# A change to a kernel

A Trainium2 kernel in Tile for eight cores. Each change is traced through the code before it is run; then its result is given, and at the end why.

## The inputs

From the reference program:

~~~python
kernel_name = 'mk_adj_resnorm_d1_adj_1024_871dae'
_drawn_inputs = setup_float32
def setup_float32(seed: int = 0):
    np.random.seed(seed)
    _w = jnp.asarray
    def _rec_inputs():
        import jax
        import jax.numpy as jnp
        _gk = jax.random.key(0)
        x = -0.0002928 + 1 * jax.random.normal(jax.random.fold_in(_gk, 1), (4096, 1024), jnp.float32)
        _a = jax.random.bernoulli(jax.random.fold_in(_gk, 2), 0.00195312, (4096, 4096))
        _af = _a.astype(jnp.float32)
        adj = _af
        return x, adj
    x, adj = _rec_inputs()
    def _L0_gnn_setup():
        import jax, jax.numpy as jnp
        import numpy as np
        N = 4096
        D_IN = 1024
        H = 16
        DH = D_IN // H
        ALPHA = 0.2
        MASK_VAL = -65500.0
        key = jax.random.key(0)
        ks = jax.random.split(key, 7)
        x = jax.random.normal(ks[0], (N, D_IN), dtype=jnp.float32)
        adj = jax.random.randint(ks[1], (N, N), 0, 2).astype(jnp.float32)
        s = 1.0 / np.sqrt(D_IN)
        W_seq = jax.random.normal(ks[2], (D_IN, D_IN), dtype=jnp.float32) * s
        a1 = jax.random.normal(ks[3], (DH,), dtype=jnp.float32) / np.sqrt(DH)
        a2 = jax.random.normal(ks[4], (DH,), dtype=jnp.float32) / np.sqrt(DH)
        W_out = jax.random.normal(ks[5], (D_IN, D_IN), dtype=jnp.float32) * s
        b_out = jax.random.normal(ks[6], (D_IN,), dtype=jnp.float32) * 0.01
        return {'x': x, 'adj': adj, 'W_seq': W_seq, 'a1': a1, 'a2': a2, 'W_out': W_out, 'b_out': b_out}
    _L0_gnn_all = _L0_gnn_setup()
    _L0_gnn_in = {k: v for k, v in _L0_gnn_all.items() if k in ('W_seq', 'a1', 'a2', 'W_out', 'b_out', )}
    del _L0_gnn_all
    return {
        "x": x,
        "adj": adj,
        "L0_gnn_W_seq": _L0_gnn_in["W_seq"],
        "L0_gnn_a1": _L0_gnn_in["a1"],
        "L0_gnn_a2": _L0_gnn_in["a2"],
        "L0_gnn_W_out": _L0_gnn_in["W_out"],
        "L0_gnn_b_out": _L0_gnn_in["b_out"],
    }
def setup_float32(seed=0):
    import zlib
    import numpy as np
    out = dict(_drawn_inputs(seed))
    spreads = {}
    factors = {'L0_gnn_b_out': 6.668}
    for name, (base, spread) in spreads.items():
        noise = np.random.default_rng([zlib.crc32(name.encode()), seed]).standard_normal(out[name].shape)
        drawn = base * np.exp(spread * noise) if base else spread * noise
        out[name] = jnp.asarray(drawn.astype(out[name].dtype))
    for name, factor in factors.items():
        out[name] = (out[name] * factor).astype(out[name].dtype)
    return out
def setup_inputs():
    return {k: jnp.asarray(v).astype(jnp.bfloat16) for k, v in setup_float32(0).items()}
~~~

## The kernel

This version passes the check below.

~~~python
from collections import deque
import concourse.bass as bass
from concourse import mybir
from concourse.masks import make_identity
from concourse.replica_groups import get_cc_xor_peer_info
ALU = mybir.AluOpType
ACTF = mybir.ActivationFunctionType
AX = mybir.AxisListType
BF = mybir.dt.bfloat16
F32 = mybir.dt.float32
F16 = mybir.dt.float16
U32 = mybir.dt.uint32
U16 = mybir.dt.uint16
N, D, H, DH = 4096, 1024, 16, 64
RT = 4
ET = 9
K = 32
F = D + 2 * H
ALPHA = 0.2
GROUPS = [list(range(8))]
def input_shard_spec():
    r = ("core_a", "core_b", "hbm")
    return {"x": (r, None), "adj": (r, None)}
def _rank0_route(arm):
    rank = arm.logical % 8
    peer = get_cc_xor_peer_info(arm.logical, rank, node_id_4=arm.node_id_4)
    route = dict(pid=peer.peer_pid, routing_id=peer.peer_routing_id, dma_engine_mask=peer.peer_dma_mask)
    return rank, route
def _arrivals_at_rank0():
    return sum(bin(get_cc_xor_peer_info(r, r, node_id_4=0).peer_dma_mask).count("1") for r in range(8))
def kernel(tc, ins, outs):
    nc = tc.nc
    x, adj = ins["x"], ins["adj"]
    w_seq, w_out = ins["L0_gnn_W_seq"], ins["L0_gnn_W_out"]
    a1, a2, b_out = ins["L0_gnn_a1"], ins["L0_gnn_a2"], ins["L0_gnn_b_out"]
    out = outs[0]
    table = nc.dram_tensor("seq_table", [8, 512, F], U16)
    table_rows = table[:, :, :].flatten().rearrange("(a b) -> a b", b=F)
    lands = [nc.dram_tensor(f"land{t}", [8, 128, D], BF) for t in range(RT)]
    on0 = nc.sync.partition_id() == 0
    ET_ = mybir.EngineType
    ordered = {ET_.PE, ET_.Activation, ET_.DVE, ET_.Pool}
    with (
        tc.sbuf_pool(name="const", bufs=1) as cp,
        tc.sbuf_pool(name="work", bufs=1) as wp,
        tc.psum_pool(name="big", bufs=3) as pb,
        tc.psum_pool(name="small", bufs=2) as ps,
        tc.manual_schedule(engines=ordered),
    ):
        nc.scalar.preload_act_table_set("natural_log_exp_and_others")
        xt = [cp.tile([128, D], BF, name=f"x{t}") for t in range(RT)]
        wseq = wp.tile([128, 8, D], BF, name="wseq", tag="b16", bufs=2)
        WT = wp.tile([128, 8, 8, 128], BF, name="WT", tag="b16", bufs=2)
        ad = [wp.tile([128, N], BF, name=f"ad{t}", tag="b8", bufs=10) for t in range(RT)]
        wv = w_seq[:, :].rearrange("(k p) n -> p k n", p=128)
        def load_x(t):
            nc.sync.dma_start(out=xt[t][:], in_=x[t * 128:(t + 1) * 128, :])
        def load_adj(t):
            nc.sync.dma_start(out=ad[t][:], in_=adj[t * 128:(t + 1) * 128, :])
        acol = cp.tile([128, 2], BF, name="acol")
        load_adj(0)
        load_x(0)
        for q in range(4):
            nc.sync.dma_start(out=wseq[:, 2 * q:2 * q + 2, :], in_=wv[:, 2 * q:2 * q + 2, :])
            if q == 0:
                for i, av in enumerate((a1, a2)):
                    for hh in range(2):
                        nc.sync.dma_start(out=acol[hh * DH:(hh + 1) * DH, i:i + 1], in_=av[:].unsqueeze(1))
        for t in range(1, RT):
            load_x(t)
        for t in range(1, RT):
            load_adj(t)
        bo = cp.tile([2, D], BF, name="bo")
        nc.vector.memset(bo[:], 1.0)
        nc.scalar.dma_start(out=bo[0:1, :], in_=b_out[:].unsqueeze(0))
        ident = cp.tile([128, 128], BF, name="ident")
        make_identity(nc, ident[:])
        ablk = cp.tile([128, 2, 2], BF, name="ablk")
        nc.vector.memset(ablk[:], 0.0)
        seg_iota = cp.tile([128, 256], BF, name="seg_iota")
        nc.gpsimd.iota(seg_iota[:], [[1, 256]], base=1, channel_multiplier=0, allow_small_or_imprecise_dtypes=True)
        seg_base = cp.tile([128, 16, 8], F32, name="seg_base")
        nc.gpsimd.iota(seg_base[:], [[256, 16], [0, 8]], base=0, channel_multiplier=0, allow_small_or_imprecise_dtypes=True)
        upper = cp.tile([128, 128], BF, name="upper")
        nc.gpsimd.memset(upper[:], 1.0)
        nc.gpsimd.affine_select(out=upper[:], in_=upper[:], compare_op=ALU.is_gt, fill=0.0, base=0, pattern=[[1, 128]], channel_multiplier=-1)
        iota_e = cp.tile([128, ET * 128], F16, name="iota_e")
        nc.gpsimd.iota(iota_e[:], [[1, ET * 128]], base=0, channel_multiplier=0, allow_small_or_imprecise_dtypes=True)
        iota_k = cp.tile([128, K], F32, name="iota_k")
        nc.gpsimd.iota(iota_k[:], [[1, K]], base=0, channel_multiplier=0, allow_small_or_imprecise_dtypes=True)
        epos = cp.tile([128, ET], F32, name="epos")
        nc.gpsimd.iota(epos[:], [[128, ET]], base=0, channel_multiplier=1, allow_small_or_imprecise_dtypes=True)
        ones_r = cp.tile([2, 128], BF, name="ones_r")
        nc.vector.memset(ones_r[:], 1.0)
        ones32 = cp.tile([32, 128], F32, name="ones32")
        nc.vector.memset(ones32[:], 1.0)
        identf = cp.tile([128, 128], F32, name="identf")
        nc.vector.tensor_copy(identf[:], ident[:])
        V = cp.tile([128, RT, K + 1 + H], F32, name="V")
        mine = cp.tile([128, RT, F], U16, name="mine")
        s2v = mine[:, :, D:F].bitcast(F32)
        s2own = cp.tile([128, RT, H], F32, name="s2own")
        s2all = cp.tile([128, 8, RT, H], F32, name="s2all")
        wa = cp.tile([128, 8, 2, 8, 2], BF, name="wa")
        wout = wp.tile([128, 8, D], BF, name="wout", tag="b16", bufs=2)
        xT = [None] * RT
        def x_transpose(t):
            pt = ps.tile([128, 8, 128], BF, name="sm")
            for k in range(8):
                nc.tensor.transpose(pt[:, k, :], xt[t][:, k * 128:(k + 1) * 128], ident[:])
            xT[t] = wp.tile([128, 8, 128], BF, name=f"xT{t}")
            nc.scalar.copy(xT[t][:], pt[:])
        def fold_scores(fill):
            pwa = ps.tile([128, 8, 8, 2, 2], F32, name="sm")
            for g in range(4):
                pt = pb.tile([128, 2, 8, 128], BF, name="mm")
                for kk in range(2):
                    for c in range(8):
                        nc.tensor.transpose(pt[:, kk, c, :], wseq[:, 2 * g + kk, c * 128:(c + 1) * 128], ident[:])
                nc.scalar.copy(WT[:, 2 * g, :, :], pt[:, 0, :, :])
                nc.scalar.copy(WT[:, 2 * g + 1, :, :], pt[:, 1, :, :])
                if g:
                    fold_mm(pwa, g - 1)
            project_seq(0)
            fold_mm(pwa, 3)
            for q in range(2):
                nc.vector.tensor_copy(wa[:, :, q, :, :], pwa[:, :, :, q, :])
        def fold_mm(pwa, g):
            for k in (2 * g, 2 * g + 1):
                for c in range(8):
                    nc.tensor.matmul(pwa[:, k, c, :, :].rearrange("p a b -> p (a b)"), WT[:, k, c, :], ablk[:].rearrange("p a b -> p (a b)"), start=True, stop=True)
        def project_seq(t):
            sq = pb.tile([128, D], F32, name="mm")
            for k in range(8):
                for hf in range(2):
                    nc.tensor.matmul(sq[:, hf * 512:(hf + 1) * 512], xT[t][:, k, :], wseq[:, k, hf * 512:(hf + 1) * 512], start=(k == 0), stop=(k == 7))
            dst = mine[:, t, 0:D].bitcast(BF)
            nc.scalar.copy(dst.rearrange("p (d h) -> p h d", h=H), sq[:].rearrange("p (h d) -> p h d", h=H))
        def project_scores(t):
            sp = ps.tile([128, 2, H], F32, name="sm")
            for k in range(8):
                nc.tensor.matmul(sp[:].rearrange("p a b -> p (a b)"), xT[t][:, k, :], wa[:, k, :, :, :].rearrange("p q c b -> p (q c b)"), start=(k == 0), stop=(k == 7))
            nc.scalar.copy(s2v[:, t, :], sp[:, 1, :])
            nc.scalar.copy(s2own[:, t, :], sp[:, 1, :])
            nc.scalar.copy(V[:, t, K + 1:], sp[:, 0, :])
        st = [dict() for _ in range(RT)]
        s1e = [cp.tile([128, ET, H], F32, name=f"s1e{t}") for t in range(RT)]
        jidx = [cp.tile([128, ET], U32, name=f"ji{t}") for t in range(RT)]
        onehot = [cp.tile([128, ET, 128], BF, name=f"oh{t}") for t in range(RT)]
        def encode(t, eng, lo=0, hi=16):
            e3 = ad[t][:].rearrange("p (s c) -> p s c", s=16)[:, lo:hi, :]
            eng.tensor_tensor(e3, e3, seg_iota[:].unsqueeze(1).to_broadcast([128, hi - lo, 256]), ALU.mult)
        def segment(t, s):
            if s == 0:
                st[t]["sl"] = wp.tile([128, 16, 8], F32, name="sl", bufs=2)
            nc.vector.max(st[t]["sl"][:, s, :], ad[t][:, s * 256:(s + 1) * 256])
        def slots(t):
            sl = st[t]["sl"]
            mk = wp.tile([128, 16, 8], F32, name="mk", bufs=2)
            deg = wp.tile([128, 1], F32, name="deg", bufs=2)
            degb = wp.tile([128, 1], BF, name="degb", bufs=2)
            half = wp.tile([128, 1], F32, name="half", bufs=2)
            nc.vector.tensor_scalar(mk[:], sl[:], 0.0, None, ALU.is_gt)
            yield 1
            nc.vector.tensor_reduce(deg[:], mk[:].rearrange("p a b -> p (a b)"), AX.X, ALU.add)
            nc.vector.tensor_tensor(mk[:], mk[:], seg_base[:], ALU.mult)
            nc.vector.tensor_copy(degb[:], deg[:])
            nc.vector.tensor_tensor(sl[:], sl[:], mk[:], ALU.add)
            nc.vector.tensor_scalar(half[:], deg[:], 0.5, -0.5, ALU.mult, ALU.add)
            st[t].update(degb=degb, half=half)
            yield 1
            cur = sl[:].rearrange("p a b -> p (a b)")
            for r in range(K // 8):
                nc.vector.max(V[:, t, 8 * r:8 * r + 8], cur)
                yield 1
                if r < K // 8 - 1:
                    nx = wp.tile([128, 128], F32, name="nx", bufs=2)
                    nc.vector.match_replace(nx[:], V[:, t, 8 * r:8 * r + 8], cur, 0.0)
                    cur = nx[:]
                    yield 1
        def ranges(t):
            half = st[t]["half"]
            po = ps.tile([128, 512], F32, name="sm")
            nc.tensor.matmul(po[:, 0:1], upper[:], st[t]["degb"][:], start=True, stop=True)
            yield 1
            nmid = wp.tile([128, 1], F32, name="nmid", bufs=2)
            nc.vector.scalar_tensor_tensor(nmid[:], po[:, 0:1], -1.0, half[:], ALU.mult, ALU.subtract)
            nc.vector.tensor_copy(V[:, t, K:K + 1], po[:, 0:1])
            dist = wp.tile([128, ET * 128], F16, name="dist", bufs=2)
            nc.scalar.activation(dist[:], iota_e[:], ACTF.Abs, bias=nmid[:])
            vh = wp.tile([128, 2, K + 1 + H], BF, name="vh", bufs=2)
            yield 1
            nc.vector.tensor_copy(vh[:, 0, :], V[:, t, :])
            yield 1
            nc.vector.tensor_tensor(vh[:, 1, :], V[:, t, :], vh[:, 0, :], ALU.subtract)
            yield 3
            OT = wp.tile([128, ET, 128], BF, name="OT", bufs=2)
            nc.vector.tensor_scalar(OT[:].rearrange("p a b -> p (a b)"), dist[:], half[:], None, ALU.is_le)
            st[t].update(OT=OT, vh=vh)
        def spread(t):
            OT, vh = st[t]["OT"], st[t]["vh"]
            ev = ps.tile([128, ET, K + 1 + H], F32, name="sm")
            for e in range(ET):
                for q in range(2):
                    nc.tensor.matmul(ev[:, e, :], OT[:, e, :], vh[:, q, :], start=(q == 0), stop=(q == 1))
            pt = pb.tile([128, 2048], BF, name="mm")
            for e in range(ET):
                nc.tensor.transpose(pt[:, e * 128:(e + 1) * 128], OT[:, e, :], ident[:])
            nc.scalar.copy(s1e[t][:], ev[:, :, K + 1:])
            nc.scalar.copy(onehot[t][:].rearrange("p a b -> p (a b)"), pt[:, 0:ET * 128])
            st[t]["ev"] = ev
            yield 5
        def pick(t):
            ev = st[t]["ev"]
            ke = wp.tile([128, ET], F32, name="ke", bufs=2)
            nc.vector.tensor_tensor(ke[:], epos[:], ev[:, :, K], ALU.subtract)
            yield 1
            sel = wp.tile([128, ET, K], F32, name="sel", bufs=2)
            nc.vector.tensor_tensor(sel[:], iota_k[:].unsqueeze(1).to_broadcast([128, ET, K]), ke[:].unsqueeze(2).to_broadcast([128, ET, K]), ALU.is_equal)
            yield 1
            nc.vector.tensor_tensor(sel[:], sel[:], ev[:, :, 0:K], ALU.mult)
            yield 1
            jf = wp.tile([128, ET], F32, name="jf", bufs=2)
            nc.vector.tensor_reduce(jf[:], sel[:], AX.X, ALU.add)
            yield 1
            nc.vector.tensor_scalar(jidx[t][:], jf[:], 1.0, 0.0, ALU.subtract, ALU.max)
        mbc = cp.tile([128, 2 * H], F32, name="mbc")
        def score_range():
            mm2 = wp.tile([128, 2, H], F32, name="mm2")
            s2r = s2all[:].rearrange("p r t h -> p h (r t)")
            nc.vector.tensor_reduce(mm2[:, 1, :], s2r, AX.X, ALU.min)
            nc.vector.tensor_reduce(mm2[:, 0, :], s2r, AX.X, ALU.max)
            nc.vector.tensor_scalar(mm2[:, 1, :], mm2[:, 1, :], -1.0, None, ALU.mult)
            pm = ps.tile([32, 128], F32, name="sm")
            nc.tensor.transpose(pm[:], mm2[:].rearrange("p a b -> p (a b)"), identf[:])
            yield 3
            mx = wp.tile([32, 1], F32, name="mx")
            nc.vector.tensor_reduce(mx[:], pm[:], AX.X, ALU.max)
            yield 1
            dg = wp.tile([32, 32], F32, name="dg")
            nc.vector.tensor_scalar(dg[:], identf[0:32, 0:32], mx[:], None, ALU.mult)
            pm2 = ps.tile([128, 32], F32, name="sm")
            nc.tensor.matmul(pm2[:], ones32[:], dg[:], start=True, stop=True)
            yield 3
            nc.vector.tensor_copy(mbc[:], pm2[:])
        CH = 3
        def gathers(t):
            gs = []
            for c in range(ET // CH):
                G = wp.tile([128, CH, F], U16, name="G", tag="b8", bufs=10)
                for q in range(CH):
                    e = CH * c + q
                    nc.gpsimd.indirect_dma_start(G[:, q, :], None, table_rows, bass.IndirectOffsetOnAxis(ap=jidx[t][:, e:e + 1], axis=0), bounds_check=N - 1, oob_is_err=False)
                gs.append(G)
            st[t]["gs"] = gs
        def weigh(t):
            u = wp.tile([128, ET, H], F32, name="u", bufs=2)
            lm = wp.tile([128, ET, H], F32, name="lm", bufs=2)
            nc.vector.tensor_tensor(lm[:], s1e[t][:], mbc[:, 0:H].unsqueeze(1).to_broadcast([128, ET, H]), ALU.add)
            nc.vector.scalar_tensor_tensor(lm[:], lm[:], ALPHA, lm[:], ALU.mult, ALU.max)
            w = wp.tile([128, ET, H], BF, name="w", bufs=3)
            for c, G in enumerate(st[t]["gs"]):
                sl = slice(CH * c, CH * c + CH)
                nc.vector.tensor_tensor(u[:, sl, :], G[:, :, D:F].bitcast(F32), s1e[t][:, sl, :], ALU.add)
            nc.vector.scalar_tensor_tensor(u[:], u[:], ALPHA, u[:], ALU.mult, ALU.max)
            nc.vector.tensor_tensor(u[:], u[:], lm[:], ALU.subtract)
            nc.scalar.activation(w[:], u[:], ACTF.Exp)
            st[t]["w"] = w
        def attend(t, c):
            if c == 0:
                st[t]["acc"] = pb.tile([128, D], F32, name="mm")
                st[t]["den"] = ps.tile([128, H], F32, name="sm")
            acc, den, w, G = st[t]["acc"], st[t]["den"], st[t]["w"], st[t]["gs"][c]
            for q in range(CH):
                e = CH * c + q
                gv = G[:, q, 0:D].bitcast(BF).rearrange("p (d h) -> p d h", h=H)
                nc.vector.tensor_tensor(gv, gv, w[:, e, :].unsqueeze(1).to_broadcast([128, DH, H]), ALU.mult)
                for hf in range(2):
                    nc.tensor.matmul(acc[:, hf * 512:(hf + 1) * 512], onehot[t][:, e, :], G[:, q, hf * 512:(hf + 1) * 512].bitcast(BF), start=(e == 0), stop=(e == ET - 1))
                nc.tensor.matmul(den[:], onehot[t][:, e, :], w[:, e, :], start=(e == 0), stop=(e == ET - 1))
        def normalize(t):
            rd = wp.tile([128, H], F32, name="rd", bufs=2)
            nc.vector.tensor_scalar(rd[:], st[t]["den"][:], 1e-30, None, ALU.max)
            nc.vector.reciprocal(rd[:], rd[:])
            hid = wp.tile([128, D], BF, name="hid", bufs=2)
            nc.vector.tensor_tensor(hid[:].rearrange("p (h d) -> p d h", h=H), st[t]["acc"][:].rearrange("p (d h) -> p d h", h=H), rd[:].unsqueeze(1).to_broadcast([128, DH, H]), ALU.mult)
            pt = ps.tile([128, 8, 128], BF, name="sm")
            for k in range(8):
                nc.tensor.transpose(pt[:, k, :], hid[:, k * 128:(k + 1) * 128], ident[:])
            hT = wp.tile([128, 8, 128], BF, name="hT", bufs=2)
            nc.scalar.copy(hT[:], pt[:])
            st[t]["hT"] = hT
        def outproj(t):
            hT = st[t]["hT"]
            po = pb.tile([128, D], F32, name="mm")
            for k in range(8):
                for hf in range(2):
                    nc.tensor.matmul(po[:, hf * 512:(hf + 1) * 512], hT[:, k, :], wout[:, k, hf * 512:(hf + 1) * 512], start=(k == 0), stop=False)
            for hf in range(2):
                nc.tensor.matmul(po[:, hf * 512:(hf + 1) * 512], ones_r[:], bo[:, hf * 512:(hf + 1) * 512], start=False, stop=True)
            neg = wp.tile([128, D], F32, name="neg")
            nc.scalar.activation(neg[:], po[:], ACTF.Relu, scale=-1.0, bias=1.0)
            ex = wp.tile([128, D], BF, name="ex", bufs=2)
            nc.scalar.activation(ex[:], neg[:], ACTF.Exp, scale=-1.0)
            st[t].update(po=po, ex=ex)
        def residual(t):
            po, ex = st[t]["po"], st[t]["ex"]
            y = wp.tile([128, D], BF, name="y", bufs=2)
            nc.vector.tensor_tensor(y[:], po[:], ex[:], ALU.max)
            sm = wp.tile([128, 4], F32, name="sm4", bufs=2)
            nc.vector.scalar_tensor_tensor(y[:], y[:], 1.0, xt[t][:], ALU.mult, ALU.add, accum_out=sm[:, 0:1])
            nc.vector.tensor_scalar(sm[:, 1:2], sm[:, 0:1], -1.0 / D, None, ALU.mult)
            nc.scalar.activation(ex[:], y[:], ACTF.Square, bias=sm[:, 1:2], accum_out=sm[:, 2:3])
            st[t].update(y=y, sm4=sm)
        def layernorm(t):
            y, sm = st[t]["y"], st[t]["sm4"]
            nc.vector.tensor_scalar(sm[:, 2:3], sm[:, 2:3], 1.0 / D, 1e-5, ALU.mult, ALU.add)
            nc.scalar.activation(sm[:, 2:3], sm[:, 2:3], ACTF.Ln)
            nc.scalar.activation(sm[:, 3:4], sm[:, 2:3], ACTF.Exp, scale=-0.5)
            o = wp.tile([128, D], BF, name="o", bufs=2)
            nc.vector.tensor_scalar(o[:], y[:], sm[:, 1:2], sm[:, 3:4], ALU.add, ALU.mult)
            st[t]["o"] = o
        with tc.collective(replica_groups=GROUPS, shared_outs=[table[:, :, :], s2all[:]], sems=RT + 1) as cc:
            def send(t):
                return cc.remote_dma_broadcast_einops(table[:, t * 128:(t + 1) * 128, :], mine[:, t, :], remote_sem=cc.sems[t], repeat="R p f -> S R p f")
            fillers = deque()
            def fill(n):
                for _ in range(n):
                    if fillers:
                        fillers.popleft()()
            def run(*stages):
                for stage in stages:
                    for n in stage:
                        fill(n)
            def queue_tile(t, enc):
                if enc:
                    for lo in range(0, 16, 4):
                        fillers.append(lambda lo=lo: encode(t, nc.vector, lo, lo + 4))
                for q in range(16):
                    fillers.append(lambda q=q: segment(t, q))
            def project(t):
                project_seq(t)
                project_scores(t)
            x_transpose(0)
            queue_tile(0, True)
            fill(4)
            for hh in range(2):
                nc.vector.tensor_copy(ablk[hh * DH:(hh + 1) * DH, :, hh], acol[hh * DH:(hh + 1) * DH, :])
            fill(99)
            run(slots(0))
            fold_scores(fill)
            queue_tile(1, True)
            project_scores(0)
            inc = send(0)
            encode(2, nc.gpsimd, 0, 8)
            for t in range(1, RT):
                x_transpose(t)
            project(1)
            send(1)
            encode(2, nc.gpsimd, 8, 16)
            project(2)
            send(2)
            encode(3, nc.gpsimd, 0, 8)
            project(3)
            inc2 = cc.remote_dma_broadcast_einops(s2all[:].rearrange("p r t h -> p r (t h)"), s2own[:].rearrange("p t h -> p (t h)"), remote_sem=cc.sems[RT], repeat="R p f -> S p R f")
            send(3)
            encode(3, nc.gpsimd, 8, 16)
            fill(99)
            queue_tile(2, False)
            run(slots(1), ranges(0), spread(0), pick(0))
            fill(99)
            queue_tile(3, False)
            run(slots(2), ranges(1), spread(1), pick(1))
            fill(99)
            cc.wait_inc(cc.sems[RT], inc2, acquire=[s2all[:]])
            rng = score_range()
            fillers.extend([lambda: next(rng, None)] * 4)
            run(slots(3), ranges(2), spread(2), pick(2))
            fill(99)
            run(ranges(3), spread(3), pick(3))
            for t in range(RT):
                cc.wait_inc(cc.sems[t], inc, acquire=[table[:, t * 128:(t + 1) * 128, :]])
        arrivals = _arrivals_at_rank0()
        out_v = out[:, :].rearrange("(r t p) f -> t r p f", t=RT, p=128)
        gathers(0)
        gathers(1)
        nc.gpsimd.dma_start(out=wout[:], in_=w_out[:, :].rearrange("(k p) n -> p k n", p=128))
        with tc.collective(replica_groups=GROUPS, shared_outs=[l[:, :, :] for l in lands], sems=RT) as cc:
            def ship(t):
                for arm in tc.SwitchCoreId([mybir.EngineType.Pool], n=128):
                    _, route = _rank0_route(arm)
                    cc.remote_dma(lands[t][arm.logical % 8, :, :], st[t]["o"][:], remote_sem=cc.sems[t], **route)
            def store(t):
                for arm in tc.SwitchCoreId([mybir.EngineType.Pool], n=128):
                    if arm.logical % 8 == 0:
                        cc.wait_inc(cc.sems[t], arrivals, acquire=[lands[t][:, :, :]])
                nc.sync.dma_start(out=out_v[t], in_=lands[t][:, :, :], cond=on0, cond_hint=True)
            weigh(0)
            for c in range(3):
                attend(0, c)
            gathers(2)
            weigh(1)
            for t in range(RT + 1):
                if t + 1 < RT:
                    attend(t + 1, 0)
                if t < RT:
                    normalize(t)
                for c in (1, 2):
                    if t + 1 < RT:
                        attend(t + 1, c)
                if t == 0:
                    gathers(3)
                if t + 2 < RT:
                    weigh(t + 2)
                if t:
                    residual(t - 1)
                    layernorm(t - 1)
                    if t > 1:
                        store(t - 2)
                    ship(t - 1)
                if t < RT:
                    outproj(t)
            store(RT - 1)
~~~

## The check

Each version is built for the chip and then run in the instruction-level simulator with its race detector on. The run must end, and the outputs must be finite and agree with the reference within bounds. A version can fail by a data race, a semaphore race, a deadlock, NaN or inf, wrong values, a read of memory that it has not written, or a refusal by the build. The simulator fills memory that was never written with NaN and refuses most reads of bytes that still belong to an earlier tile. Tile gives a tile its slot at its first write; tiles of one tag take their slots in the order in which the code first writes them, while other ready work may be reordered; a deadlock over slots is found when the kernel is built. The race detector takes semaphore waits and drains, with what follows from them, as order. Queue order serves between TensorE's matmuls and transposes, except in the row-tile case below; on another engine it does not order a compute instruction's write after an earlier compute instruction's read, whatever the distance. It also counts as data races, when nothing orders them, two engines on one PSUM bank and 32-partition quadrant, reads included; two matmuls from different row tiles of one tiling mode into one bank and quadrant; and two Pool instructions in which different Q7 cores both read or both write the same 16 partitions, the cores being counted from each operand's start partition. A wait on an engine's compute instruction covers its earlier compute instructions. Most reads of SBUF or PSUM bytes last written under another tensor's name are refused, padding included.

## Change 1, to the kernel above

~~~diff
--- before.py
+++ after.py
@@ -27,7 +27,7 @@
     route = dict(pid=peer.peer_pid, routing_id=peer.peer_routing_id, dma_engine_mask=peer.peer_dma_mask)
     return rank, route
 def _arrivals_at_rank0():
-    return sum(bin(get_cc_xor_peer_info(r, r, node_id_4=0).peer_dma_mask).count("1") for r in range(8))
+    return sum(bin(get_cc_xor_peer_info(r, r, node_id_4=0).peer_dma_mask).count("1") for r in range(1, 8))
 def kernel(tc, ins, outs):
     nc = tc.nc
     x, adj = ins["x"], ins["adj"]
@@ -123,6 +123,7 @@
                     fold_mm(pwa, g - 1)
             project_seq(0)
             fold_mm(pwa, 3)
+            fill(4)
             for q in range(2):
                 nc.vector.tensor_copy(wa[:, :, q, :, :], pwa[:, :, :, q, :])
         def fold_mm(pwa, g):
@@ -266,18 +267,17 @@
             nc.vector.tensor_tensor(u[:], u[:], lm[:], ALU.subtract)
             nc.scalar.activation(w[:], u[:], ACTF.Exp)
             st[t]["w"] = w
-        def attend(t, c):
-            if c == 0:
+        def attend(t, e):
+            if e == 0:
                 st[t]["acc"] = pb.tile([128, D], F32, name="mm")
                 st[t]["den"] = ps.tile([128, H], F32, name="sm")
-            acc, den, w, G = st[t]["acc"], st[t]["den"], st[t]["w"], st[t]["gs"][c]
-            for q in range(CH):
-                e = CH * c + q
-                gv = G[:, q, 0:D].bitcast(BF).rearrange("p (d h) -> p d h", h=H)
-                nc.vector.tensor_tensor(gv, gv, w[:, e, :].unsqueeze(1).to_broadcast([128, DH, H]), ALU.mult)
-                for hf in range(2):
-                    nc.tensor.matmul(acc[:, hf * 512:(hf + 1) * 512], onehot[t][:, e, :], G[:, q, hf * 512:(hf + 1) * 512].bitcast(BF), start=(e == 0), stop=(e == ET - 1))
-                nc.tensor.matmul(den[:], onehot[t][:, e, :], w[:, e, :], start=(e == 0), stop=(e == ET - 1))
+            acc, den, w, G = st[t]["acc"], st[t]["den"], st[t]["w"], st[t]["gs"][e // CH]
+            q = e % CH
+            gv = G[:, q, 0:D].bitcast(BF).rearrange("p (d h) -> p d h", h=H)
+            nc.vector.tensor_tensor(gv, gv, w[:, e, :].unsqueeze(1).to_broadcast([128, DH, H]), ALU.mult)
+            for hf in range(2):
+                nc.tensor.matmul(acc[:, hf * 512:(hf + 1) * 512], onehot[t][:, e, :], G[:, q, hf * 512:(hf + 1) * 512].bitcast(BF), start=(e == 0), stop=(e == ET - 1))
+            nc.tensor.matmul(den[:], onehot[t][:, e, :], w[:, e, :], start=(e == 0), stop=(e == ET - 1))
         def normalize(t):
             rd = wp.tile([128, H], F32, name="rd", bufs=2)
             nc.vector.tensor_scalar(rd[:], st[t]["den"][:], 1e-30, None, ALU.max)
@@ -290,34 +290,42 @@
             hT = wp.tile([128, 8, 128], BF, name="hT", bufs=2)
             nc.scalar.copy(hT[:], pt[:])
             st[t]["hT"] = hT
-        def outproj(t):
+        def outproj(t, parts):
             hT = st[t]["hT"]
             po = pb.tile([128, D], F32, name="mm")
-            for k in range(8):
-                for hf in range(2):
-                    nc.tensor.matmul(po[:, hf * 512:(hf + 1) * 512], hT[:, k, :], wout[:, k, hf * 512:(hf + 1) * 512], start=(k == 0), stop=False)
-            for hf in range(2):
-                nc.tensor.matmul(po[:, hf * 512:(hf + 1) * 512], ones_r[:], bo[:, hf * 512:(hf + 1) * 512], start=False, stop=True)
             neg = wp.tile([128, D], F32, name="neg")
-            nc.scalar.activation(neg[:], po[:], ACTF.Relu, scale=-1.0, bias=1.0)
             ex = wp.tile([128, D], BF, name="ex", bufs=2)
-            nc.scalar.activation(ex[:], neg[:], ACTF.Exp, scale=-1.0)
+            for p in range(parts):
+                for k in range(8):
+                    for hf in range(2)[p * 2 // parts:(p + 1) * 2 // parts]:
+                        nc.tensor.matmul(po[:, hf * 512:(hf + 1) * 512], hT[:, k, :], wout[:, k, hf * 512:(hf + 1) * 512], start=(k == 0), stop=False)
+                for hf in range(2)[p * 2 // parts:(p + 1) * 2 // parts]:
+                    nc.tensor.matmul(po[:, hf * 512:(hf + 1) * 512], ones_r[:], bo[:, hf * 512:(hf + 1) * 512], start=False, stop=True)
+                sl = slice(p * D // parts, (p + 1) * D // parts)
+                nc.scalar.activation(neg[:, sl], po[:, sl], ACTF.Relu, scale=-1.0, bias=1.0)
+                nc.scalar.activation(ex[:, sl], neg[:, sl], ACTF.Exp, scale=-1.0)
             st[t].update(po=po, ex=ex)
-        def residual(t):
+        def residual(t, parts=1):
             po, ex = st[t]["po"], st[t]["ex"]
             y = wp.tile([128, D], BF, name="y", bufs=2)
-            nc.vector.tensor_tensor(y[:], po[:], ex[:], ALU.max)
-            sm = wp.tile([128, 4], F32, name="sm4", bufs=2)
-            nc.vector.scalar_tensor_tensor(y[:], y[:], 1.0, xt[t][:], ALU.mult, ALU.add, accum_out=sm[:, 0:1])
-            nc.vector.tensor_scalar(sm[:, 1:2], sm[:, 0:1], -1.0 / D, None, ALU.mult)
+            sm = wp.tile([128, 6], F32, name="sm6", bufs=2)
+            for p in range(parts):
+                sl = slice(p * D // parts, (p + 1) * D // parts)
+                nc.vector.tensor_tensor(y[:, sl], po[:, sl], ex[:, sl], ALU.max)
+                nc.vector.scalar_tensor_tensor(y[:, sl], y[:, sl], 1.0, xt[t][:, sl], ALU.mult, ALU.add, accum_out=sm[:, 4 + p:5 + p])
+            if parts == 2:
+                nc.vector.tensor_tensor(sm[:, 4:5], sm[:, 4:5], sm[:, 5:6], ALU.add)
+            nc.vector.tensor_scalar(sm[:, 1:2], sm[:, 4:5], -1.0 / D, None, ALU.mult)
             nc.scalar.activation(ex[:], y[:], ACTF.Square, bias=sm[:, 1:2], accum_out=sm[:, 2:3])
-            st[t].update(y=y, sm4=sm)
-        def layernorm(t):
-            y, sm = st[t]["y"], st[t]["sm4"]
+            st[t].update(y=y, sm=sm)
+        def variance(t):
+            sm = st[t]["sm"]
             nc.vector.tensor_scalar(sm[:, 2:3], sm[:, 2:3], 1.0 / D, 1e-5, ALU.mult, ALU.add)
             nc.scalar.activation(sm[:, 2:3], sm[:, 2:3], ACTF.Ln)
             nc.scalar.activation(sm[:, 3:4], sm[:, 2:3], ACTF.Exp, scale=-0.5)
-            o = wp.tile([128, D], BF, name="o", bufs=2)
+        def scale(t):
+            y, sm = st[t]["y"], st[t]["sm"]
+            o = wp.tile([128, D], BF, name="o", bufs=3)
             nc.vector.tensor_scalar(o[:], y[:], sm[:, 1:2], sm[:, 3:4], ALU.add, ALU.mult)
             st[t]["o"] = o
         with tc.collective(replica_groups=GROUPS, shared_outs=[table[:, :, :], s2all[:]], sems=RT + 1) as cc:
@@ -348,8 +356,8 @@
                 nc.vector.tensor_copy(ablk[hh * DH:(hh + 1) * DH, :, hh], acol[hh * DH:(hh + 1) * DH, :])
             fill(99)
             run(slots(0))
+            queue_tile(1, True)
             fold_scores(fill)
-            queue_tile(1, True)
             project_scores(0)
             inc = send(0)
             encode(2, nc.gpsimd, 0, 8)
@@ -375,9 +383,13 @@
             cc.wait_inc(cc.sems[RT], inc2, acquire=[s2all[:]])
             rng = score_range()
             fillers.extend([lambda: next(rng, None)] * 4)
-            run(slots(3), ranges(2), spread(2), pick(2))
+            both = [slots(2), slots(3)]
+            while both:
+                for stage in list(both):
+                    if next(stage, None) is None:
+                        both.remove(stage)
+                    fill(1)
             fill(99)
-            run(ranges(3), spread(3), pick(3))
             for t in range(RT):
                 cc.wait_inc(cc.sems[t], inc, acquire=[table[:, t * 128:(t + 1) * 128, :]])
         arrivals = _arrivals_at_rank0()
@@ -385,39 +397,51 @@
         gathers(0)
         gathers(1)
         nc.gpsimd.dma_start(out=wout[:], in_=w_out[:, :].rearrange("(k p) n -> p k n", p=128))
+        weigh(0)
+        fillers.extend([lambda e=e: attend(0, e) for e in range(ET)])
+        run(ranges(2), spread(2), pick(2))
+        gathers(2)
+        run(ranges(3), spread(3), pick(3))
+        fill(99)
+        weigh(1)
         with tc.collective(replica_groups=GROUPS, shared_outs=[l[:, :, :] for l in lands], sems=RT) as cc:
             def ship(t):
+                o = st[t]["o"]
                 for arm in tc.SwitchCoreId([mybir.EngineType.Pool], n=128):
-                    _, route = _rank0_route(arm)
-                    cc.remote_dma(lands[t][arm.logical % 8, :, :], st[t]["o"][:], remote_sem=cc.sems[t], **route)
+                    rank, route = _rank0_route(arm)
+                    if rank:
+                        cc.remote_dma(lands[t][rank, :, :], o[:], remote_sem=cc.sems[t], **route)
+                nc.sync.dma_start(out=out_v[t][0], in_=o[:], cond=on0, cond_hint=True)
             def store(t):
                 for arm in tc.SwitchCoreId([mybir.EngineType.Pool], n=128):
                     if arm.logical % 8 == 0:
                         cc.wait_inc(cc.sems[t], arrivals, acquire=[lands[t][:, :, :]])
-                nc.sync.dma_start(out=out_v[t], in_=lands[t][:, :, :], cond=on0, cond_hint=True)
-            weigh(0)
-            for c in range(3):
-                attend(0, c)
-            gathers(2)
-            weigh(1)
+                nc.sync.dma_start(out=out_v[t][1:8], in_=lands[t][1:8, :, :], cond=on0, cond_hint=True)
             for t in range(RT + 1):
-                if t + 1 < RT:
-                    attend(t + 1, 0)
+                def edges(lo, hi):
+                    if t + 1 < RT:
+                        for e in range(lo, hi):
+                            attend(t + 1, e)
+                edges(0, 2)
                 if t < RT:
                     normalize(t)
-                for c in (1, 2):
-                    if t + 1 < RT:
-                        attend(t + 1, c)
+                edges(2, 3)
+                if t:
+                    residual(t - 1, 2 if t == RT else 1)
                 if t == 0:
                     gathers(3)
-                if t + 2 < RT:
-                    weigh(t + 2)
+                edges(3, 5)
                 if t:
-                    residual(t - 1)
-                    layernorm(t - 1)
+                    variance(t - 1)
+                if t < RT:
+                    outproj(t, 2 if t == RT - 1 else 1)
+                edges(5, 7)
+                if t:
+                    scale(t - 1)
                     if t > 1:
                         store(t - 2)
                     ship(t - 1)
-                if t < RT:
-                    outproj(t)
+                edges(7, 9)
+                if t + 2 < RT:
+                    weigh(t + 2)
             store(RT - 1)
~~~

### Trace

1. Hunks in order.
 - `_arrivals_at_rank0` sums over ranks 1 to 7 (semaphore target of the `lands` wait).
 - `fold_scores` gains `fill(4)` ahead of the `wa` copies.
 - `attend(t, e)` handles one edge block instead of three; tags mm (`acc`) and sm (`den`).
 - `outproj(t, parts)` can split by 512 columns; `neg`, `ex`, `po`.
 - `residual` splits likewise; `sm` becomes [128, 6] under a new tag sm6; `layernorm` splits into `variance` and `scale`; `o` has 3 buffers.
 - `queue_tile(1, True)` moves ahead of `fold_scores`.
 - `run(slots(3), ranges(2), ...)` becomes a lockstep loop over `slots(2)` and `slots(3)`; tags sl, mk, deg, degb, half, nx.
 - `weigh(0)`, `attend(0, e)` as fillers, `gathers(2)` and `weigh(1)` move ahead of the second collective; ranges/spread/pick of tiles 2 and 3 move there out of the first collective.
 - `ship` skips rank 0, which stores its own `o`; `store` covers rows 1:8; the last loop is re-interleaved.

2. Arrivals. Does the wait still equal the increments? Only `if rank:` arms call `cc.remote_dma`, and the sum drops exactly rank 0's mask. `store` reads `lands[t][1:8]`, so the unwritten block 0 is never read. The count agrees.

3. `fill(4)` with the moved `queue_tile(1, True)`. The filler queue is empty after `fill(99)` and `run(slots(0))`. The four popped fillers are `encode(1, nc.vector, ...)` on `ad[1]`, loaded by `load_adj(1)`. The 16 `segment(1, q)` fillers stay queued and the later `fill(99)` runs them before `run(slots(1), ...)`. Nothing reads `ad[1]` in between.

4. PSUM for `attend(0, e)` as fillers. mm has 3 slots of two banks, sm 2 slots of one bank. `ranges(2)` writes `po` in one sm slot, then `yield 1` runs `attend(0, 0)`: `den` takes the other and keeps it until `normalize(0)`. `ev` of tile 2 needs `po`'s slot, whose readers (`nmid` and the `V` copy) come earlier. `po` and `ev` of tile 3 follow in that same slot, after `pick(2)` has read `ev`. At t=0, `den` of tile 1 takes it after `pick(3)`, and `normalize(0)` frees the other by reading `den` before its `pt`. mm holds `acc` of tile 0 plus two passing `pt` tiles, at most 3. No cycle over PSUM.

5. The last loop, mm at t=1: `acc` 1, `po` 0 and `acc` 2 make 3. `normalize(1)` frees `acc` 1 and `residual(0)` frees `po` 0 before `outproj(1)` writes. At t=4, `residual(3, 2)` reads both halves of `po` and sums columns 4 and 5 of `sm`, both written by `accum_out`. Columns 1 to 4 are written before their reads as well.

6. Space: `o` adds 2 KiB. b16: 2 × 16384 = 32768. b8: 10 × 8192 = 81920. The const pool, padded to 32 bytes, comes to about 39584. The other work tags come to about 54016 (xT 8192; hid, hT, neg, ex and y 4096 each; o 6144; dist and OT 4608 each; the rest small). Total 208288 bytes, against about 208 KiB as the Trainium skill's SBUF page gives for usable space per partition. It fits by about 4,500 bytes.

7. The lockstep loop. Which tags does a second live `slots` generator load? `sl`: tiles 2 and 3, two slots, with `sl` 1 finished. `mk` and `deg`: one each per generator, two slots. `half` and `degb`: tiles 2 and 3 stay live until their `ranges`, two slots, and tile 1's are read in `ranges(1)` beforehand. These fit.

8. `nx` has `bufs=2`, unchanged. One generator alone holds the old `cur` and the new `nx`: `nc.vector.match_replace(nx[:], V[...], cur, 0.0)` reads the old tile while writing the new one, so one chain needs both slots. With `both = [slots(2), slots(3)]`, each pass advances each generator by one yield. K // 8 = 4, so `match_replace` runs at r = 0, 1, 2.
 - Passes 1 and 2: mask and index work for both.
 - Pass 3: `max` r=0 for tiles 2 and 3.
 - Pass 4: tile 2 writes nx(2,0) from `sl`, slot A; tile 3 writes nx(3,0), slot B.
 - Pass 5: `max` r=1 reads nx(2,0), then nx(3,0).
 - Pass 6: tile 2 must write nx(2,1) while reading nx(2,0).

9. Can pass 6 obtain a slot? A belongs to nx(2,0), whose last reader is this very `match_replace`. B belongs to nx(3,0), whose last reader is tile 3's `match_replace` at r=1, issued next. `ordered` contains DVE, so that one cannot go first; and if it could, it would need a third slot for nx(3,1) just the same. Do the fillers help? `fill(1)` only steps `score_range`, which touches sm, mm2, mx, dg and `mbc`, never nx. Earlier nx tiles are already dead and release nothing more. Three tiles must be live in two slots, so the wait is circular.

10. A second fault in the same loop. The unchanged line `run(slots(2), ranges(1), spread(1), pick(1))` has already run `slots(2)`, including `nc.vector.tensor_tensor(sl[:], sl[:], mk[:], ALU.add)`. A second `slots(2)` adds `seg_base` again, turning an entry c + 256s into c + 512s. For s ≥ 8 the index is 4096 or more, past `bounds_check=N - 1`; with `oob_is_err=False`, rows of `G` could be left unwritten, and for s from 1 to 7 wrong rows are gathered. This would give a bad read or wrong values in tile 2, if execution got that far.

11. Remaining buffers. `gathers(2)` takes b8 slots freed from `ad`, and `gathers(3)` takes the last `ad` slot plus two from tile 0's finished `G`. `w` has 3 slots, and `weigh(3)` comes after tile 0's last use. `mbc` is complete before `weigh(0)`, because the four `next(rng, None)` fillers cover three yields and the final copy. These close.

12. Ranking. The nx cycle holds under any order of the two `match_replace` chains and is found when the kernel is built, ahead of any run. The doubled index offset would show only in execution. The forecast is a deadlock over the two `nx` slots at the second `match_replace` of tile 2 in the lockstep loop.

Verdict before the run: it deadlocks (chance of passing: 3 in 100).

### Result

The version deadlocked.

~~~text
concourse.bass_interp.DeadlockException: Deadlock detected!
Tile nx_787 (needed by I-788, InstMatchReplace from kernel.py::179) is waiting for a slot of tag 'nx' (without tag= or offset=, a tile's tag is its name) of pool 'work' (bufs=2); all of that tag's slots are held by nx_781, nx_783.
If the tiles on a line above must be live at the same time, raise bufs= for their tag or give some of them another tag.
Core 0, ins I-790, InstMatchReplace from kernel.py::179 deadlocked waiting for instruction I-788, InstMatchReplace from kernel.py::179 to start in instruction I-790
Core 0, ins I-791, InstMax from kernel.py::175 deadlocked waiting for instruction I-788, InstMatchReplace from kernel.py::179 to complete in instruction I-791
Core 0, ins I-791, InstMax from kernel.py::175 deadlocked waiting for instruction I-790, InstMatchReplace from kernel.py::179 to start in instruction I-791
Core 0, ins I-792, InstMax from kernel.py::175 deadlocked waiting for instruction I-791, InstMax from kernel.py::175 to start in instruction I-792
Core 0, ins I-794, InstMatchReplace from kernel.py::179 deadlocked waiting for instruction I-788, InstMatchReplace from kernel.py::179 to complete in instruction I-794
Core 0, ins I-794, InstMatchReplace from kernel.py::179 deadlocked waiting for instruction I-791, InstMax from kernel.py::175 to complete in instruction I-794
Core 0, ins I-794, InstMatchReplace from kernel.py::179 deadlocked waiting for instruction I-792, InstMax from kernel.py::175 to start in instruction I-794
Core 0, ins I-796, InstMatchReplace from kernel.py::179 deadlocked waiting for instruction I-790, InstMatchReplace f
~~~

## Trying a fix

Steps 8 and 9 found it: nx_781 and nx_783 are the r=0 tiles of tiles 2 and 3, and nx_787, needed by I-788, is tile 2's r=1 tile. I-790 queues behind. Two slots per chain cure it; the repeated `slots(2)` of step 10 goes too.

~~~diff
--- before.py
+++ after.py
@@ -176,5 +176,5 @@
                 yield 1
                 if r < K // 8 - 1:
-                    nx = wp.tile([128, 128], F32, name="nx", bufs=2)
+                    nx = wp.tile([128, 128], F32, name="nx", bufs=4)
                     nc.vector.match_replace(nx[:], V[:, t, 8 * r:8 * r + 8], cur, 0.0)
                     cur = nx[:]
@@ -379,5 +379,5 @@
             fill(99)
             queue_tile(3, False)
-            run(slots(2), ranges(1), spread(1), pick(1))
+            run(ranges(1), spread(1), pick(1))
             fill(99)
             cc.wait_inc(cc.sems[RT], inc2, acquire=[s2all[:]])
~~~

Four `nx` slots hold the old and new tile of both chains. The two extra slots add 1024 bytes, bringing 208288 to 209312 of about 208 KiB. Without the earlier `slots(2)`, `seg_base` is added once, and tile 2's segments are complete after the preceding `fill(99)`. `ranges(1)` reads its `half` before the lockstep writes new ones. The remaining risk lies in the rewritten `ship` and the early `attend(0, e)`, both unreached so far, but their slots and counts agree. Chance of passing: 86 in 100.

The patched version was refused by the build.

~~~text
ValueError: After the barrier signal I-1036 (kernel.py:407), a core can reach the end of the program without waiting for the barrier (by arm 4 of any switch_core_id). On that path, issue one of the tc.collective's transfers or signals, or call its wait_entry_barrier.
~~~

### A second try, on top of the first

The `nx` message is gone; the first cause held, and a fault hidden behind it shows. Line 407 is the second `with tc.collective(...)`, whose entry sends barrier signal I-1036. Its only transfers are in `ship`, and change 1 put them under `if rank:`. An arm with rank 0, likely arm 4, issues none. In `store` it has only `cc.wait_inc`, which executes nothing, and the direct `nc.sync.dma_start` is outside the collective, so that core ends without waiting for the barrier. Its path needs one transfer. Rank 0 sends its tile 0 to itself again, so `sems[0]` counts ranks 0 to 7 and `store(0)` reads blocks 0 to 7. Tiles 1 to 3 keep the direct store. The first collective's sends run on all cores.

~~~diff
--- before.py
+++ after.py
@@ -27,6 +27,6 @@
     route = dict(pid=peer.peer_pid, routing_id=peer.peer_routing_id, dma_engine_mask=peer.peer_dma_mask)
     return rank, route
-def _arrivals_at_rank0():
-    return sum(bin(get_cc_xor_peer_info(r, r, node_id_4=0).peer_dma_mask).count("1") for r in range(1, 8))
+def _arrivals_at_rank0(first):
+    return sum(bin(get_cc_xor_peer_info(r, r, node_id_4=0).peer_dma_mask).count("1") for r in range(first, 8))
 def kernel(tc, ins, outs):
     nc = tc.nc
@@ -393,5 +393,5 @@
             for t in range(RT):
                 cc.wait_inc(cc.sems[t], inc, acquire=[table[:, t * 128:(t + 1) * 128, :]])
-        arrivals = _arrivals_at_rank0()
+        arrivals = [_arrivals_at_rank0(min(t, 1)) for t in range(RT)]
         out_v = out[:, :].rearrange("(r t p) f -> t r p f", t=RT, p=128)
         gathers(0)
@@ -410,12 +410,13 @@
                 for arm in tc.SwitchCoreId([mybir.EngineType.Pool], n=128):
                     rank, route = _rank0_route(arm)
-                    if rank:
+                    if rank or t == 0:
                         cc.remote_dma(lands[t][rank, :, :], o[:], remote_sem=cc.sems[t], **route)
-                nc.sync.dma_start(out=out_v[t][0], in_=o[:], cond=on0, cond_hint=True)
+                if t:
+                    nc.sync.dma_start(out=out_v[t][0], in_=o[:], cond=on0, cond_hint=True)
             def store(t):
                 for arm in tc.SwitchCoreId([mybir.EngineType.Pool], n=128):
                     if arm.logical % 8 == 0:
-                        cc.wait_inc(cc.sems[t], arrivals, acquire=[lands[t][:, :, :]])
-                nc.sync.dma_start(out=out_v[t][1:8], in_=lands[t][1:8, :, :], cond=on0, cond_hint=True)
+                        cc.wait_inc(cc.sems[t], arrivals[t], acquire=[lands[t][:, :, :]])
+                nc.sync.dma_start(out=out_v[t][min(t, 1):8], in_=lands[t][min(t, 1):8, :, :], cond=on0, cond_hint=True)
             for t in range(RT + 1):
                 def edges(lo, hi):
~~~

At t=0 every arm of `ship` issues a transfer, so every core meets the entry barrier. Tile 0 takes the route and count of the kernel before change 1; for tiles 1 to 3 the count stays at ranks 1 to 7 and block 0 is stored directly. Each output block is written once, and no tile or space is added. The remaining risk is a refusal of the later rank 0 arms that send nothing, or a race in the reordered loop. Chance of passing: 84 in 100.

The patched version passed the check.

The pass confirms the `nx` slots, the single `slots(2)` and the barrier path together; no run tested a hunk alone, and the patched version was not run on a chip. The patch cures both build faults. It gives up rank 0's direct store of tile 0. "Its path needs one transfer" is too strict: the message also accepts a signal or `wait_entry_barrier`, another place to mend. The direct `nc.sync.dma_start`, which the try calls outside the collective, stands inside its `with` block; it is only not one of the `cc` transfers or signals. By the code, `bufs=3` also suffices.

## Why change 1 failed

The rule for `nx` is the check's: slots go at first write, in code order. Before the change one chain finished before the next began, so two slots served. The build adds a second rule: after a collective's barrier signal, every core's path needs a transfer, a signal or `wait_entry_barrier`. Rank 0's own send in `ship` had met it.

On a chip. The build stops while the instructions are being ordered, so no program exists and nothing reaches a chip.

The trace in hindsight. The forecast was right. Steps 8 and 9 decided it, with three live `nx` tiles against two slots.

Step 10 is right that `slots(2)` is called twice; the patched version removes the first call. Its arithmetic holds: with c at least 1 and s = 8 the entry c + 512s is at least 4097, and the index, which is one less, at least 4096, beyond N - 1 = 4095. Its effect was not run.

Step 2 matched the arrivals to the `if rank:` arms, but did not ask whether rank 0, which then sent nothing in the second collective, still waited for its entry barrier. The build refused that once the deadlock was gone. The patched version lets rank 0 send tile 0 and counts that send for tile 0.

Step 12's "under any order of the two `match_replace` chains" is too wide: it holds once the first `nx` of both tiles fills the two slots, whichever second `match_replace` comes first. Run one chain after the other, as the kernel above does, and two slots suffice.

To carry over. When two generators that each chain a tile into its successor are interleaved, count the live tiles of that tag over both chains against `bufs`, and check that neither generator has already been run on the same tile elsewhere. When a transfer is taken out of one rank's arm, check the arrival count and also that this rank still waits for the collective's entry barrier.
